# A change to a kernel

A Trainium2 kernel in raw Bass. Each change is traced through the code before it is run; then its result is given, and at the end why.

## The inputs

From the reference program:

~~~python
kernel_name = 'mk_lm_tower_d1_tok_ids1024_r4_fb086f'
~~~

The reference program's inputs, by name, type and shape:

~~~text
x: int32 [8, 1024]
L0_tok_token_table: float32 [12500, 128]
L0_tok_op_table: float32 [10, 128]
L0_tok_var_table: float32 [10, 128]
L0_tok_const_table: float32 [10, 128]
L0_tok_struct_table: float32 [10, 128]
L0_tok_special_table: float32 [12460, 128]
L0_attn_W_Q: float32 [8, 256, 32]
L0_attn_W_K: float32 [8, 256, 32]
L0_attn_W_V: float32 [8, 256, 32]
L0_attn_W_G: float32 [256, 256]
L0_attn_W_O: float32 [256, 256]
L0_attn_gn_weight: float32 [256]
L0_attn_gn_bias: float32 [256]
L0_ffn_rhs: float32 [256, 256]
~~~

## The kernel

This version passes the check below. Parts that the changes do not touch are left out, as marked.

~~~python
from contextlib import ExitStack
import numpy as np
import concourse.bass as bass
from concourse import mybir
P = 128
BATCH, SEQ = 8, 1024
D = 256
HEADS, HD = 8, 32
PT = SEQ // P
TILES = BATCH * PT
KC = D // P
HG = 2
HPG = HEADS // HG
LAST = 4
TAB_CUT = 2
LEAD = 2
HEAD = LAST + 2
EPS = 1e-5
ROUND = 1.5 * 2.0 ** 23
QMAX = 127.0
FLT_MAX = 3.4e38
ALU = mybir.AluOpType
ACT = mybir.ActivationFunctionType
# ... lines 24 to 27 left out
AX = mybir.AxisListType
def live(it, o):
    return not isinstance(it, int) or 0 <= 8 * it + o < TILES
def above(count):
    return not isinstance(count, int) or count > 0
def in_reg(eng, count):
    return count if isinstance(count, int) else eng.to_reg(count)
def slots(eng, slot):
    for o in range(HEAD):
        slot(0, o)
    with eng.Fori(0, BATCH - 1) as it:
        for o in range(HEAD, HEAD + PT):
            slot(it, o)
    for o in range(TILES - PT + HEAD, TILES + LAST):
        slot(0, o)
def build(nc, ids, table, cos_t, sin_t, w_nat, w_rev, w_g, w_o, gn, rhs, ident_d, mean_d, out):
    with ExitStack() as ctx:
        def sb(name, shape, dt=F32):
            return ctx.enter_context(nc.sbuf_tensor(name, shape, dt))
        def psum(name, shape, dt=F32):
            return ctx.enter_context(nc.psum_tensor(name, shape, dt))
        def sem(name):
            return ctx.enter_context(nc.semaphore(name))
# ... lines 51 to 56 left out
        bank_o = psum("bank_o", [P, 2, D])
        ps_var = bank_kv[:, D:]
        ps_xt = ps_s[0][:, 0:KC, :].rearrange("p c n -> p (c n)")
        ps_qt = ps_s[1][:, 0:KC, :].rearrange("p c n -> p (c n)")
        ps_kv, ps_yt = bank_kv[:, 0:HG * HD], bank_y[:, :]
        ps_out, ps_acc = bank_o[:, 0, :], bank_o[:, 1, :]
# ... lines 63 to 76 left out
        head_mean = sb("head_mean", [P, P])
        ones = sb("ones", [P, P])
        eps_col = sb("eps_col", [P, 1])
# ... lines 80 to 90 left out
        h0 = sb("h0", [P, PT, D])
# ... lines 92 to 104 left out
        vg_sb = sb("vg_sb", [P, 4, 2, D])
# ... lines 106 to 110 left out
        qbd = sb("qbd", [P, 4, HG, HPG, P])
        kT = sb("kT", [P, 2, HG, P])
        sT = sb("sT", [P, 2, HG, HPG, P])
        state = sb("state", [P, 2, HG, HD])
        y2 = sb("y2", [P, D])
        ln_var = sb("ln_var", [P, D])
        y_rstd = sb("y_rstd", [P, HG, P])
        y_scaled = sb("y_scaled", [P, HG, P])
        zT = sb("zT", [P, 2, HG, P])
        zT_hi = sb("zT_hi", [P, HG, P], F32R)
        zT_lo = sb("zT_lo", [P, HG, P], F32R)
        wo_hi = sb("wo_hi", [P, KC, D], F32R)
        wo_lo = sb("wo_lo", [P, KC, D], F32R)
        h2 = sb("h2", [P, 2, D])
        stats2 = sb("stats2", [P, 6])
        mv2 = sb("mv2", [P, 2])
        ve2 = sb("ve2", [P, 1])
        rstd2 = sb("rstd2", [P, 1])
        x2 = sb("x2", [P, D])
        amax = sb("amax", [P, 1])
        x2_scale = sb("x2_scale", [P, 2])
        x2_inv = sb("x2_inv", [P, 1])
        q_cut = sb("q_cut", [P, D])
        q_big = sb("q_big", [P, D])
        qT = sb("qT", [P, KC, P], BF16)
        deq = sb("deq", [P, 2, D])
# ... lines 137 to 141 left out
        setup_dve = sem("setup_dve")
# ... lines 143 to 174 left out
        s_masked = [sem(f"s_masked{g}") for g in range(HG)]
        kv_done = sem("kv_done")
        state_done = sem("state_done")
        y_done = sem("y_done")
        y2_done = sem("y2_done")
        var_done = sem("var_done")
        ln_done = sem("ln_done")
        y_rstd_done = sem("y_rstd_done")
        y_scaled_done = sem("y_scaled_done")
        z_done = sem("z_done")
        z_hi_done = sem("z_hi_done")
        z_lo_done = sem("z_lo_done")
        out_done = sem("out_done")
        h2_done = sem("h2_done")
        stats2_done = sem("stats2_done")
        mv2_done = sem("mv2_done")
        ve2_done = sem("ve2_done")
        rstd2_done = sem("rstd2_done")
        x2_done = sem("x2_done")
        amax_done = sem("amax_done")
        scale_done = sem("scale_done")
        inv_done = sem("inv_done")
        cut_done = sem("cut_done")
        q_done = sem("q_done")
        qt_done = sem("qt_done")
        qt_copied = sem("qt_copied")
        acc_done = sem("acc_done")
        deq_done = sem("deq_done")
        res_done = sem("res_done")
        LOADS, LATE_LOADS = 4, 4
# ... lines 205 to 217 left out
            def slot(it, o):
                f = o - LAST
                if live(it, f):
                    sp.wait_ge(res_done, 8 * it + f + 1)
                    sp.dma_start(out[bass.ds((8 * it + f) * P, P), :], res[:, f % PT, :])\
                      .then_inc(stored[f % PT], 16)
# ... lines 224 to 244 left out
            def norm1(it, a):
                pool.wait_ge(mv1_done, 8 * it + a + 1)
                if above(8 * it + a):
                    pool.wait_ge(rstd1_done, 8 * it + a)
                nc.gpsimd.tensor_tensor(ve1[:, :], mv1[:, 1:2], pool_eps[:, :], ALU.add)\
                  .then_inc(ve1_done, 1)
                pool.wait_ge(ve1_done, 8 * it + a + 1)
                if above(8 * it + a):
                    pool.wait_ge(xhat_done, 8 * it + a)
                nc.gpsimd.tensor_tensor(rstd1[:, :], ve1[:, :], neg_half[:, :], ALU.pow)\
                  .then_inc(rstd1_done, 1)
            def slot(it, o):
                if live(it, o + LEAD):
                    gather(it, o + LEAD)
                b, c, d, e, f = o, o - 1, o - 2, o - 3, o - LAST
                if live(it, e):
                    pool.wait_ge(z_hi_done, 8 * it + e + 1)
                    if above(8 * it + e):
                        pool.wait_ge(out_done, 8 * it + e)
                    nc.gpsimd.tensor_tensor(zT_lo[:, :, :], zT[:, e % 2, :, :], zT_hi[:, :, :].bitcast(F32),
                                            ALU.subtract).then_inc(z_lo_done, 1)
                if live(it, o + 1):
                    norm1(it, o + 1)
                if live(it, b):
                    pool.wait_ge(rot_done, 8 * it + b + 1)
                    nc.gpsimd.tensor_tensor(qk_rot[:, b % 2, :], rot_a[:, :], rot_b[:, :], ALU.add)\
                      .then_inc(rot_added, 1)
                if live(it, e):
                    pool.wait_ge(mv2_done, 8 * it + e + 1)
                    if above(8 * it + e):
                        pool.wait_ge(rstd2_done, 8 * it + e)
                    nc.gpsimd.tensor_tensor(ve2[:, :], mv2[:, 1:2], pool_eps[:, :], ALU.add)\
                      .then_inc(ve2_done, 1)
                    pool.wait_ge(ve2_done, 8 * it + e + 1)
                    if above(8 * it + e):
                        pool.wait_ge(x2_done, 8 * it + e)
                    nc.gpsimd.tensor_tensor(rstd2[:, :], ve2[:, :], neg_half[:, :], ALU.pow)\
                      .then_inc(rstd2_done, 1)
                if live(it, f):
                    pool.wait_ge(deq_done, 8 * it + f + 1)
                    if live(it, f - 2):
                        pool.wait_ge(stored[(f - 2) % PT], 16 * (it + (f - 2) // PT + 1))
                    nc.gpsimd.tensor_tensor(res[:, f % PT, :], deq[:, f % 2, :], h2[:, f % 2, :],
                                            ALU.add).then_inc(res_done, 1)
                if live(it, c):
                    for g in range(HG):
                        copied = in_reg(pool, 8 * it + c + 1)
                        pool.wait_ge(setup_pool, 1)
                        pool.wait_ge(s_copied[g], copied)
                        sg = sT[:, c % 2, g, :, :]
                        nc.gpsimd.affine_select(out=sg, in_=sg, compare_op=ALU.is_ge, fill=0.0,
                                                base=0 if g == 0 else 1 - P, pattern=[[0, HPG], [1, P]],
                                                channel_multiplier=-1 if g == 0 else 1)\
                          .then_inc(s_masked[g], 1)
# ... lines 299 to 305 left out
        def _(dve):
            n = [0]
            def next_step():
                n[0] += 1
                return n[0]
            def pairs(x):
                return x.rearrange("p (h s e) -> p h s e", s=2, e=HD // 2)
            def swapped(x):
                return pairs(x)[:, :, ::-1, :]
            def layer_stats1(it, a):
                dve.wait_ge(gathered[a % PT], 16 * (it + a // PT) + 16)
                if above(8 * it + a):
                    dve.wait_ge(mv1_done, 8 * it + a)
                nc.vector.bn_stats(stats1[:, :], h0[:, a % PT, :]).then_inc(stats1_done, 1)
            def layer_aggr1(it, a):
                ready, read = in_reg(dve, 8 * it + a + 1), in_reg(dve, 8 * it + a)
                dve.wait_ge(setup_dve, 1)
                dve.wait_ge(stats1_done, ready)
                if above(read):
                    dve.wait_ge(ve1_done, read)
                    dve.wait_ge(xhat_done, read)
                nc.vector.bn_aggr(mv1[:, :], stats1[:, :]).then_inc(mv1_done, 1)
            def normalise1(it, a):
                dve.wait_ge(rstd1_done, 8 * it + a + 1)
                if above(8 * it + a):
                    dve.wait_ge(xt_done, 8 * it + a)
                nc.vector.tensor_scalar(xhat[:, :], h0[:, a % PT, :], mv1[:, 0:1], rstd1[:, :],
                                        ALU.subtract, ALU.mult).then_inc(xhat_done, 1)
            rhs_t = bank_o[:, :, :].rearrange("p m (c n) -> p m c n", n=P)
            def quantise_rhs():
                dve.wait_ge(setup_pe, 1)
                for m in range(2):
                    nc.vector.tensor_reduce(rq_amax[:, m:m + 1], rhs_t[:, m, :, :], AX.XY, ALU.max,
                                            apply_absolute_value=True).then_inc(setup_dve, 1)
                    dve.wait_ge(setup_dve, next_step())
                nc.vector.tensor_scalar(rq_scale[:, :], rq_amax[:, :], 1e-12, 1.0 / QMAX, ALU.max, ALU.mult).then_inc(setup_dve, 1)
                dve.wait_ge(setup_dve, next_step())
                nc.vector.reciprocal(rq_inv[:, :], rq_scale[:, :]).then_inc(setup_dve, 1)
                dve.wait_ge(setup_dve, next_step())
                for m in range(2):
                    rt = rq_t[:, m, :]
                    nc.vector.tensor_scalar(rt, rhs_t[:, m, :, :].rearrange("p a b -> p (a b)"),
                                            rq_inv[:, m:m + 1], QMAX, ALU.mult, ALU.min).then_inc(setup_dve, 1)
                    dve.wait_ge(setup_dve, next_step())
                    nc.vector.tensor_scalar(rt, rt, -QMAX, ROUND, ALU.max, ALU.add).then_inc(setup_dve, 1)
                    dve.wait_ge(setup_dve, next_step())
                    nc.vector.tensor_scalar(rt, rt, ROUND, None, ALU.subtract).then_inc(setup_dve, 1)
                    dve.wait_ge(setup_dve, next_step())
                    nc.vector.tensor_scalar(rq_row[:, m, :], ones[:, :], rq_scale[:, m:m + 1], None, ALU.mult).then_inc(setup_dve, 1)
                    dve.wait_ge(setup_dve, next_step())
                marks["quantised"] = n[0]
            def fetch_rhs():
                dve.wait_ge(setup_pe, 2)
                for c in range(KC):
                    nc.vector.tensor_copy(rhs_q[:, c, :], rhs_t[:, c, :, :].rearrange("p a b -> p (a b)")).then_inc(setup_dve, 1)
                    dve.wait_ge(setup_dve, next_step())
                nc.vector.tensor_copy(rhs_scale[:, :], ps_yt).then_inc(setup_dve, 1)
                dve.wait_ge(setup_dve, next_step())
                marks["all"] = n[0]
            def low_part(it, a):
                dve.wait_ge(xt_copied, 8 * it + a + 1)
                if above(8 * it + a - 1):
                    dve.wait_ge(g_done, 8 * it + a - 1)
                nc.vector.tensor_tensor(xT_lo[:, a % 2, :, :], xT[:, a % 2, :, :],
                                        xT_hi[:, a % 2, :, :].bitcast(F32), ALU.subtract).then_inc(lo_done, 1)
# ... lines 371 to 399 left out
            def scale_y(it, d):
                dve.wait_ge(y_rstd_done, 8 * it + d + 1)
                if above(8 * it + d):
                    dve.wait_ge(z_done, 8 * it + d)
                for g in range(HG):
                    ins = nc.vector.scalar_tensor_tensor(y_scaled[:, g, :], ps_yt[:, g * P:g * P + P],
                                                         gn_sb[:, g:g + 1], y_rstd[:, g, :],
                                                         ALU.mult, ALU.mult)
                ins.then_inc(y_scaled_done, 1)
            def gate_y(it, d):
                dve.wait_ge(y_scaled_done, 8 * it + d + 1)
                if above(8 * it + d - 1):
                    dve.wait_ge(z_lo_done, 8 * it + d - 1)
                for g in range(HG):
                    ins = nc.vector.scalar_tensor_tensor(zT[:, d % 2, g, :], y_scaled[:, g, :],
                                                         gn_sb[:, 2 + g:3 + g], gate[:, d % 4, g, :],
                                                         ALU.add, ALU.mult)
                ins.then_inc(z_done, 1)
            def slot(it, o):
                a, b, c, d, e, f = o + 1, o, o - 1, o - 2, o - 3, o - LAST
                t = 8 * it
                if o == 1:
                    fetch_rhs()
                if o == 2:
                    dve.wait_ge(loaded_tab[1], 32)
                    dve.wait_ge(loaded_late, 16 * LATE_LOADS)
                    dve.wait_ge(setup_act, 3)
                    nc.vector.tensor_tensor(wo_lo[:, :, :], wo_sb[:, :, :], wo_hi[:, :, :].bitcast(F32),
                                            ALU.subtract).then_inc(setup_dve, 1)
                if live(it, a):
                    layer_stats1(it, a)
# ... lines 431 to 446 left out
                if live(it, b):
# ... lines 448 to 450 left out
                    nc.vector.tensor_tensor(pairs(rot_b[:, D + P:]), swapped(bank_rev[:, 0:P]),
                                            pairs(sin_sb[:, b % PT, D + P:]), ALU.mult).then_inc(rot_done, 1)
                if live(it, e):
                    dve.wait_ge(out_done, t + e + 1)
                    if above(t + e - 1):
                        dve.wait_ge(res_done, t + e - 1)
                    nc.vector.tensor_tensor(h2[:, e % 2, :], ps_out, h0[:, e % PT, :], ALU.add)\
                      .then_inc(h2_done, 1)
                if live(it, e):
                    dve.wait_ge(h2_done, t + e + 1)
                    if above(t + e):
                        dve.wait_ge(mv2_done, t + e)
                    nc.vector.bn_stats(stats2[:, :], h2[:, e % 2, :]).then_inc(stats2_done, 1)
                if live(it, a):
                    normalise1(it, a)
                if live(it, e):
                    ready, read = in_reg(dve, t + e + 1), in_reg(dve, t + e)
                    dve.wait_ge(setup_dve, 1)
                    dve.wait_ge(stats2_done, ready)
                    if above(read):
                        dve.wait_ge(x2_done, read)
                    nc.vector.bn_aggr(mv2[:, :], stats2[:, :]).then_inc(mv2_done, 1)
                if live(it, c):
                    dve.wait_ge(sig_done, t + c + 1)
                    if above(t + c - 3):
                        dve.wait_ge(z_done, t + c - 3)
                    nc.vector.tensor_tensor(gate[:, c % 4, :, :].rearrange("p g n -> p (g n)"), vg_sb[:, c % 4, 1, :],
                                            sig[:, :], ALU.mult).then_inc(gate_done, 1)
                if live(it, f):
                    dve.wait_ge(acc_done, t + f + 1)
                    if above(t + f - 1):
                        dve.wait_ge(res_done, t + f - 1)
                    nc.vector.scalar_tensor_tensor(deq[:, f % 2, :], ps_acc, x2_scale[:, f % 2:f % 2 + 1],
                                                   rhs_scale[:, :], ALU.mult, ALU.mult).then_inc(deq_done, 1)
                drain = o > TILES
                if live(it, d) and drain:
                    scale_y(it, d)
                    gate_y(it, d)
                if live(it, e):
                    dve.wait_ge(rstd2_done, t + e + 1)
                    if above(t + e):
                        dve.wait_ge(cut_done, t + e)
                    nc.vector.tensor_scalar(x2[:, :], h2[:, e % 2, :], mv2[:, 0:1], rstd2[:, :],
                                            ALU.subtract, ALU.mult).then_inc(x2_done, 1)
                if live(it, e):
                    dve.wait_ge(x2_done, t + e + 1)
                    if above(t + e):
                        dve.wait_ge(scale_done, t + e)
                    nc.vector.tensor_reduce(amax[:, :], x2[:, :], AX.X, ALU.max,
                                            apply_absolute_value=True).then_inc(amax_done, 1)
                if live(it, e):
                    dve.wait_ge(amax_done, t + e + 1)
                    if above(t + e - 1):
                        dve.wait_ge(deq_done, t + e - 1)
                    nc.vector.tensor_scalar(x2_scale[:, e % 2:e % 2 + 1], amax[:, :], 1e-12, 1.0 / QMAX,
                                            ALU.max, ALU.mult).then_inc(scale_done, 1)
                    dve.wait_ge(scale_done, t + e + 1)
                    if above(t + e):
                        dve.wait_ge(cut_done, t + e)
                    nc.vector.reciprocal(x2_inv[:, :], x2_scale[:, e % 2:e % 2 + 1]).then_inc(inv_done, 1)
                if live(it, d) and not drain:
                    scale_y(it, d)
                if live(it, a):
                    low_part(it, a)
                if live(it, d) and not drain:
                    gate_y(it, d)
                if live(it, e):
                    dve.wait_ge(inv_done, t + e + 1)
                    if above(t + e):
                        dve.wait_ge(q_done, t + e)
                    nc.vector.tensor_scalar(q_cut[:, :], x2[:, :], x2_inv[:, :], QMAX, ALU.mult, ALU.min)\
                      .then_inc(cut_done, 1)
                if live(it, c) and c % PT < PT - 1:
                    u = 7 * (it + c // PT) + c % PT
                    dve.wait_ge(kv_done, u + 1)
                    if above(t + c):
                        dve.wait_ge(y_done, t + c)
                    new = state[:, (c + 1) % 2, :, :].rearrange("p g n -> p (g n)")
                    if c % PT == 0:
                        nc.vector.tensor_copy(new, ps_kv).then_inc(state_done, 1)
                    else:
                        if above(u):
                            dve.wait_ge(state_done, u)
                        nc.vector.tensor_tensor(new, ps_kv, state[:, c % 2, :, :].rearrange("p g n -> p (g n)"),
                                                ALU.add).then_inc(state_done, 1)
                if live(it, e):
                    dve.wait_ge(cut_done, t + e + 1)
                    if above(t + e):
                        dve.wait_ge(qt_done, t + e)
                    nc.vector.tensor_scalar(q_big[:, :], q_cut[:, :], -QMAX, ROUND, ALU.max, ALU.add)\
                      .then_inc(q_done, 1)
            low_part(0, 0)
            quantise_rhs()
            dve.wait_ge(loaded_tab[0], 32)
            slots(dve, slot)
        @block.tensor
        def _(pe):
            rhs_t = bank_o[:, :, :].rearrange("p m (c n) -> p m c n", n=P)
            def transpose_rhs():
                pe.wait_ge(loaded_late, 16 * LATE_LOADS)
                for m in range(2):
                    for c in range(KC):
                        ins = pe.transpose(rhs_t[:, m, c, :], rhs_sb[:, c, m * P:m * P + P], ident[:, :])
                ins.then_inc(setup_pe, 1)
            def return_rhs():
                pe.wait_ge(setup_dve, marks["quantised"])
                for c in range(KC):
                    for m in range(2):
                        pe.transpose(rhs_t[:, c, m, :], rq_t[:, m, c * P:c * P + P], ident[:, :])
                for m in range(2):
                    ins = pe.transpose(ps_yt[:, m * P:m * P + P], rq_row[:, m, :], ident[:, :])
                ins.then_inc(setup_pe, 1)
            pe.wait_ge(loaded, 16 * LOADS)
            pe.wait_ge(setup_dve, marks["cleared"])
            def transpose_x(it, a):
                pe.wait_ge(xhat_done, 8 * it + a + 1)
                if above(8 * it + a - 1):
                    pe.wait_ge(s_copied[0], 8 * it + a - 1)
                for c in range(KC):
                    ins = pe.transpose(ps_xt[:, c * P:c * P + P], xhat[:, c * P:c * P + P], ident[:, :])
                ins.then_inc(xt_done, 1)
            def transpose_q(it, d, f):
                pe.wait_ge(q_done, 8 * it + f + 1)
                if live(it, d):
                    pe.wait_ge(s_copied[1], 8 * it + d + 1)
                for k in range(KC):
                    ins = pe.transpose(ps_qt[:, k * P:k * P + P], q_big[:, k * P:k * P + P], ident[:, :])
                ins.then_inc(qt_done, 1)
            def slot(it, o):
                a, b, c, d, e, f = o + 1, o, o - 1, o - 2, o - 3, o - LAST
                t = 8 * it
                if o == 2:
                    pe.wait_ge(setup_dve, marks["all"] + 1)
                if live(it, b):
                    pe.wait_ge(hi_done, t + b + 1)
# ... lines 586 to 611 left out
                    return_rhs()
                if early:
                    transpose_x(it, a)
                drain = o >= TILES
                if live(it, f) and not drain:
                    transpose_q(it, d, f)
                if live(it, e):
                    pe.wait_ge(z_hi_done, t + e + 1)
                    if above(t + e - 1):
                        pe.wait_ge(deq_done, t + e - 1)
                    for n, w in enumerate((wo_hi, wo_lo)):
                        for k in range(KC):
                            pe.matmul(ps_out, zT_hi[:, k, :], w[:, k, :], start=(n + k == 0), stop=False)
                    pe.wait_ge(z_lo_done, t + e + 1)
                    for k in range(KC):
                        ins = pe.matmul(ps_out, zT_lo[:, k, :], wo_hi[:, k, :], start=False, stop=(k == KC - 1))
                    ins.then_inc(out_done, 1)
                if live(it, f) and drain:
                    transpose_q(it, d, f)
                if live(it, d):
                    if above(t + d):
                        pe.wait_ge(y_scaled_done, t + d)
                    if d % PT:
                        pe.wait_ge(state_done, 7 * (it + d // PT) + d % PT)
                    for g in range(HG):
                        pe.wait_ge(s_masked[g], t + d + 1)
                        for h in range(HPG):
                            rows = slice(h * HD, h * HD + HD)
                            ins = pe.matmul(ps_yt[rows, g * P:g * P + P],
                                            vg_sb[:, d % 4, 0, g * P + h * HD:g * P + h * HD + HD],
                                            sT[:, d % 2, g, h, :], start=True, stop=d % PT == 0)
                        if d % PT:
                            for h in range(HPG):
                                rows = slice(h * HD, h * HD + HD)
                                ins = pe.matmul(ps_yt[rows, g * P:g * P + P], state[:, d % 2, g, :],
                                                qbd[:, d % 4, g, h, :], start=False, stop=True)
                    ins.then_inc(y_done, 1)
                if live(it, c):
                    pe.wait_ge(qkt_copied, t + c + 1)
                    if live(it, b):
                        pe.wait_ge(xt_copied, t + b + 1)
                    if above(t + c - 2):
                        pe.wait_ge(qt_copied, t + c - 2)
                    for step in range(P // 32):
                        for g in range(HG):
# ... lines 657 to 660 left out
                            if first + 32 == P:
                                ins.then_inc(s_done[g], 1)
                if live(it, f):
                    pe.wait_ge(qt_copied, t + f + 1)
                    if live(it, e):
                        pe.wait_ge(h2_done, t + e + 1)
                    for k in range(KC):
                        ins = pe.matmul(ps_acc, qT[:, k, :], rhs_q[:, k, :], start=(k == 0), stop=(k == KC - 1))
                    ins.then_inc(acc_done, 1)
                if live(it, d):
                    pe.wait_ge(y2_done, t + d + 1)
                    pe.wait_ge(state_done, 7 * (it + d // PT) + min(d % PT, PT - 2) + 1)
                    pe.matmul(ps_var, head_mean[:, :], y2[:, :], start=True, stop=True).then_inc(var_done, 1)
                if live(it, b):
                    pe.wait_ge(rot_added, t + b + 1)
                    if above(t + b):
# ... lines 677 to 708 left out
        def _(act):
# ... lines 710 to 712 left out
            def fetch_q(it, f):
                act.wait_ge(qt_done, 8 * it + f + 1)
                if above(8 * it + f):
                    act.wait_ge(acc_done, 8 * it + f)
                nc.scalar.activation(qT[:, :, :].rearrange("p c n -> p (c n)"), ps_qt, ACT.Copy,
                                     bias=-ROUND).then_inc(qt_copied, 1)
            def copy_xt(it, a):
                act.wait_ge(xt_done, 8 * it + a + 1)
                if above(8 * it + a - 1):
                    act.wait_ge(g_done, 8 * it + a - 1)
                nc.scalar.copy(xT_hi[:, a % 2, :, :], ps_s[0][:, 0:KC, :]).then_inc(hi_done, 1)
                nc.scalar.copy(xT[:, a % 2, :, :], ps_s[0][:, 0:KC, :]).then_inc(xt_copied, 1)
                act.wait_ge(hi_done, 8 * it + a + 1)
                nc.scalar.copy(xr_hi[:, a % 2, :, :], xT_hi[:, a % 2, :, ::-1].bitcast(F32)).then_inc(hi_reversed, 1)
            def reverse_low(it, a):
                act.wait_ge(lo_done, 8 * it + a + 1)
                nc.scalar.copy(xr_lo[:, a % 2, :, :], xT_lo[:, a % 2, :, ::-1].bitcast(F32)).then_inc(lo_reversed, 1)
            def slot(it, o):
                a, b, c, d, e, f = o + 1, o, o - 1, o - 2, o - 3, o - LAST
                t = 8 * it
                if o == 1:
                    act.wait_ge(loaded_late, 16 * LATE_LOADS)
                    nc.scalar.copy(wo_hi[:, :, :], wo_sb[:, :, :]).then_inc(setup_act, 1)
                if live(it, c):
                    act.wait_ge(g_done, t + c + 1)
# ... lines 738 to 744 left out
                if live(it, b):
                    reverse_low(it, b)
                if live(it, e):
                    act.wait_ge(z_done, t + e + 1)
                    if above(t + e):
                        act.wait_ge(out_done, t + e)
                    nc.scalar.copy(zT_hi[:, :, :], zT[:, e % 2, :, :]).then_inc(z_hi_done, 1)
                if live(it, c):
                    act.wait_ge(qkt_done, t + c + 1)
                    if above(t + c - 3):
                        act.wait_ge(y_done, t + c - 3)
                    for h in range(HPG):
                        rows = slice(h * HD, h * HD + HD)
# ... lines 758 to 760 left out
                    if above(t + c - 1):
                        act.wait_ge(s_done[1], t + c - 1)
                    nc.scalar.copy(kT[:, c % 2, :, :], ps_qkt[:, 2:4, :]).then_inc(qkt_copied, 1)
                if live(it, f) and not live(it, c):
                    fetch_q(it, f)
                if live(it, b):
                    act.wait_ge(rot_done, t + b + 1)
                    if above(t + b - 3):
                        act.wait_ge(y_done, t + b - 3)
                    nc.scalar.copy(vg_sb[:, b % 4, 0, 0:P], bank_nat[:, D + P:])
                    nc.scalar.copy(vg_sb[:, b % 4, 0, P:], bank_rev[:, P:D]).then_inc(v_copied, 1)
                if live(it, c):
                    act.wait_ge(g_den_done, t + c + 1)
                    if above(t + c):
                        act.wait_ge(sig_done, t + c)
                    nc.scalar.activation(g_log[:, :], g_den[:, :], ACT.Ln).then_inc(g_log_done, 1)
                    act.wait_ge(g_log_done, t + c + 1)
                    if above(t + c):
                        act.wait_ge(gate_done, t + c)
                    nc.scalar.activation(sig[:, :], g_log[:, :], ACT.Exp, scale=-1.0).then_inc(sig_done, 1)
                if live(it, d):
                    act.wait_ge(y_done, t + d + 1)
                    if above(t + d):
                        act.wait_ge(var_done, t + d)
                    nc.scalar.activation(y2[:, :], ps_yt, ACT.Square).then_inc(y2_done, 1)
                def copy_scores(g):
                    act.wait_ge(s_done[g], t + c + 1)
                    if above(t + c - 1):
                        act.wait_ge(y_done, t + c - 1)
                    nc.scalar.copy(sT[:, c % 2, g, :, :], ps_s[g][:, :, :]).then_inc(s_copied[g], 1)
                if live(it, c):
                    copy_scores(0)
                if live(it, d):
                    act.wait_ge(var_done, t + d + 1)
                    if above(t + d):
                        act.wait_ge(y_rstd_done, t + d)
                    nc.scalar.activation(ln_var[:, :], ps_var, ACT.Ln, bias=eps_col[:, :]).then_inc(ln_done, 1)
                if live(it, c):
                    copy_scores(1)
                if live(it, d):
                    act.wait_ge(ln_done, t + d + 1)
                    if above(t + d):
                        act.wait_ge(y_scaled_done, t + d)
                    nc.scalar.activation(y_rstd[:, :, :].rearrange("p g n -> p (g n)"), ln_var[:, :], ACT.Exp,
                                         scale=-0.5).then_inc(y_rstd_done, 1)
                if live(it, a):
                    copy_xt(it, a)
            act.wait_ge(setup_dve, marks["centred"])
            nc.scalar.copy(w_nat_hi[:, :, :], w_nat_sb[:, :, :]).then_inc(setup_act, 1)
            nc.scalar.copy(w_rev_hi[:, :, :], w_rev_sb[:, :, :]).then_inc(setup_act, 1)
            copy_xt(0, 0)
            act.wait_ge(setup_pool, 6)
# ... lines 813 to 830 left out
    def lay(x):
        x = x.reshape(PT, P, 2 * D).transpose(1, 0, 2).copy()
        x[:, :, D + P:] = x[::-1, :, D + P:]
        return x.astype(f)
    return lay(cos_t), lay(sin_t)
def kernel(x, L0_tok_token_table, L0_tok_op_table, L0_tok_var_table, L0_tok_const_table, L0_tok_struct_table,
# ... lines 837 to 840 left out
    def arr(a):
        return np.asarray(a)
    def rows(w):
        return np.ascontiguousarray(w.reshape(KC, P, -1).transpose(1, 0, 2))
    def heads(w, pairs):
        w = arr(w).transpose(1, 0, 2)
        if pairs:
            w = w.reshape(D, HEADS, HD // 2, 2).transpose(0, 1, 3, 2)
        return w.reshape(D, HEADS * HD)
# ... lines 850 to 869 left out
    args = [nc.dram_tensor(f"in_{n}", a.shape, mybir.dt.from_np(a.dtype), kind="ExternalInput").ap()
            for n, a in arrays.items()]
    out = nc.dram_tensor("out", (TILES * P, D), F32, kind="ExternalOutput").ap()
# ... lines 873 to 876 left out
~~~

## The check

Each version is built for the chip and then run in the instruction-level simulator with its race detector on. The run must end, and the outputs must be finite and agree with the reference within bounds. A version can fail by a data race, a semaphore race, a deadlock, NaN or inf, wrong values, a read of memory that it has not written, or a refusal by the build. The simulator fills memory that was never written with NaN and refuses most reads of bytes that still belong to an earlier tile.

## Change 1, to the kernel above

~~~diff
--- before.py
+++ after.py
@@ -415,9 +415,83 @@
                                                          gn_sb[:, 2 + g:3 + g], gate[:, d % 4, g, :],
                                                          ALU.add, ALU.mult)
                 ins.then_inc(z_done, 1)
+            def residual(it, e):
+                dve.wait_ge(out_done, 8 * it + e + 1)
+                if above(8 * it + e - 1):
+                    dve.wait_ge(res_done, 8 * it + e - 1)
+                nc.vector.tensor_tensor(h2[:, e % 2, :], ps_out, h0[:, e % PT, :], ALU.add)\
+                  .then_inc(h2_done, 1)
+            def layer_stats2(it, e):
+                dve.wait_ge(h2_done, 8 * it + e + 1)
+                if above(8 * it + e):
+                    dve.wait_ge(mv2_done, 8 * it + e)
+                nc.vector.bn_stats(stats2[:, :], h2[:, e % 2, :]).then_inc(stats2_done, 1)
+            def layer_aggr2(it, e):
+                ready, read = in_reg(dve, 8 * it + e + 1), in_reg(dve, 8 * it + e)
+                dve.wait_ge(setup_dve, 1)
+                dve.wait_ge(stats2_done, ready)
+                if above(read):
+                    dve.wait_ge(x2_done, read)
+                nc.vector.bn_aggr(mv2[:, :], stats2[:, :]).then_inc(mv2_done, 1)
+            def normalise2(it, e):
+                dve.wait_ge(rstd2_done, 8 * it + e + 1)
+                if above(8 * it + e):
+                    dve.wait_ge(cut_done, 8 * it + e)
+                nc.vector.tensor_scalar(x2[:, :], h2[:, e % 2, :], mv2[:, 0:1], rstd2[:, :],
+                                        ALU.subtract, ALU.mult).then_inc(x2_done, 1)
+            def row_maximum(it, e):
+                dve.wait_ge(x2_done, 8 * it + e + 1)
+                if above(8 * it + e):
+                    dve.wait_ge(scale_done, 8 * it + e)
+                nc.vector.tensor_reduce(amax[:, :], x2[:, :], AX.X, ALU.max,
+                                        apply_absolute_value=True).then_inc(amax_done, 1)
+            def row_scale(it, e):
+                dve.wait_ge(amax_done, 8 * it + e + 1)
+                if above(8 * it + e - 1):
+                    dve.wait_ge(deq_done, 8 * it + e - 1)
+                nc.vector.tensor_scalar(x2_scale[:, e % 2:e % 2 + 1], amax[:, :], 1e-12, 1.0 / QMAX,
+                                        ALU.max, ALU.mult).then_inc(scale_done, 1)
+                dve.wait_ge(scale_done, 8 * it + e + 1)
+                if above(8 * it + e):
+                    dve.wait_ge(cut_done, 8 * it + e)
+                nc.vector.reciprocal(x2_inv[:, :], x2_scale[:, e % 2:e % 2 + 1]).then_inc(inv_done, 1)
+            def cut_q(it, e):
+                dve.wait_ge(inv_done, 8 * it + e + 1)
+                if above(8 * it + e):
+                    dve.wait_ge(q_done, 8 * it + e)
+                nc.vector.tensor_scalar(q_cut[:, :], x2[:, :], x2_inv[:, :], QMAX, ALU.mult, ALU.min)\
+                  .then_inc(cut_done, 1)
+            def round_q(it, e):
+                dve.wait_ge(cut_done, 8 * it + e + 1)
+                if above(8 * it + e):
+                    dve.wait_ge(qt_done, 8 * it + e)
+                nc.vector.tensor_scalar(q_big[:, :], q_cut[:, :], -QMAX, ROUND, ALU.max, ALU.add)\
+                  .then_inc(q_done, 1)
+            def dequantise(it, f):
+                dve.wait_ge(acc_done, 8 * it + f + 1)
+                if above(8 * it + f - 1):
+                    dve.wait_ge(res_done, 8 * it + f - 1)
+                nc.vector.scalar_tensor_tensor(deq[:, f % 2, :], ps_acc, x2_scale[:, f % 2:f % 2 + 1],
+                                               rhs_scale[:, :], ALU.mult, ALU.mult).then_inc(deq_done, 1)
             def slot(it, o):
                 a, b, c, d, e, f = o + 1, o, o - 1, o - 2, o - 3, o - LAST
                 t = 8 * it
+                if o > TILES:
+                    if live(it, e):
+                        residual(it, e)
+                        layer_stats2(it, e)
+                        layer_aggr2(it, e)
+                    if live(it, d):
+                        scale_y(it, d)
+                        gate_y(it, d)
+                    if live(it, e):
+                        normalise2(it, e)
+                        row_maximum(it, e)
+                        row_scale(it, e)
+                        cut_q(it, e)
+                        round_q(it, e)
+                    dequantise(it, f)
+                    return
                 if o == 1:
                     fetch_rhs()
                 if o == 2:
@@ -451,25 +525,13 @@
                     nc.vector.tensor_tensor(pairs(rot_b[:, D + P:]), swapped(bank_rev[:, 0:P]),
                                             pairs(sin_sb[:, b % PT, D + P:]), ALU.mult).then_inc(rot_done, 1)
                 if live(it, e):
-                    dve.wait_ge(out_done, t + e + 1)
-                    if above(t + e - 1):
-                        dve.wait_ge(res_done, t + e - 1)
-                    nc.vector.tensor_tensor(h2[:, e % 2, :], ps_out, h0[:, e % PT, :], ALU.add)\
-                      .then_inc(h2_done, 1)
-                if live(it, e):
-                    dve.wait_ge(h2_done, t + e + 1)
-                    if above(t + e):
-                        dve.wait_ge(mv2_done, t + e)
-                    nc.vector.bn_stats(stats2[:, :], h2[:, e % 2, :]).then_inc(stats2_done, 1)
+                    residual(it, e)
+                if live(it, e):
+                    layer_stats2(it, e)
                 if live(it, a):
                     normalise1(it, a)
                 if live(it, e):
-                    ready, read = in_reg(dve, t + e + 1), in_reg(dve, t + e)
-                    dve.wait_ge(setup_dve, 1)
-                    dve.wait_ge(stats2_done, ready)
-                    if above(read):
-                        dve.wait_ge(x2_done, read)
-                    nc.vector.bn_aggr(mv2[:, :], stats2[:, :]).then_inc(mv2_done, 1)
+                    layer_aggr2(it, e)
                 if live(it, c):
                     dve.wait_ge(sig_done, t + c + 1)
                     if above(t + c - 3):
@@ -477,49 +539,21 @@
                     nc.vector.tensor_tensor(gate[:, c % 4, :, :].rearrange("p g n -> p (g n)"), vg_sb[:, c % 4, 1, :],
                                             sig[:, :], ALU.mult).then_inc(gate_done, 1)
                 if live(it, f):
-                    dve.wait_ge(acc_done, t + f + 1)
-                    if above(t + f - 1):
-                        dve.wait_ge(res_done, t + f - 1)
-                    nc.vector.scalar_tensor_tensor(deq[:, f % 2, :], ps_acc, x2_scale[:, f % 2:f % 2 + 1],
-                                                   rhs_scale[:, :], ALU.mult, ALU.mult).then_inc(deq_done, 1)
-                drain = o > TILES
-                if live(it, d) and drain:
-                    scale_y(it, d)
-                    gate_y(it, d)
-                if live(it, e):
-                    dve.wait_ge(rstd2_done, t + e + 1)
-                    if above(t + e):
-                        dve.wait_ge(cut_done, t + e)
-                    nc.vector.tensor_scalar(x2[:, :], h2[:, e % 2, :], mv2[:, 0:1], rstd2[:, :],
-                                            ALU.subtract, ALU.mult).then_inc(x2_done, 1)
-                if live(it, e):
-                    dve.wait_ge(x2_done, t + e + 1)
-                    if above(t + e):
-                        dve.wait_ge(scale_done, t + e)
-                    nc.vector.tensor_reduce(amax[:, :], x2[:, :], AX.X, ALU.max,
-                                            apply_absolute_value=True).then_inc(amax_done, 1)
-                if live(it, e):
-                    dve.wait_ge(amax_done, t + e + 1)
-                    if above(t + e - 1):
-                        dve.wait_ge(deq_done, t + e - 1)
-                    nc.vector.tensor_scalar(x2_scale[:, e % 2:e % 2 + 1], amax[:, :], 1e-12, 1.0 / QMAX,
-                                            ALU.max, ALU.mult).then_inc(scale_done, 1)
-                    dve.wait_ge(scale_done, t + e + 1)
-                    if above(t + e):
-                        dve.wait_ge(cut_done, t + e)
-                    nc.vector.reciprocal(x2_inv[:, :], x2_scale[:, e % 2:e % 2 + 1]).then_inc(inv_done, 1)
-                if live(it, d) and not drain:
+                    dequantise(it, f)
+                if live(it, e):
+                    normalise2(it, e)
+                if live(it, e):
+                    row_maximum(it, e)
+                if live(it, e):
+                    row_scale(it, e)
+                if live(it, d):
                     scale_y(it, d)
                 if live(it, a):
                     low_part(it, a)
-                if live(it, d) and not drain:
+                if live(it, d):
                     gate_y(it, d)
                 if live(it, e):
-                    dve.wait_ge(inv_done, t + e + 1)
-                    if above(t + e):
-                        dve.wait_ge(q_done, t + e)
-                    nc.vector.tensor_scalar(q_cut[:, :], x2[:, :], x2_inv[:, :], QMAX, ALU.mult, ALU.min)\
-                      .then_inc(cut_done, 1)
+                    cut_q(it, e)
                 if live(it, c) and c % PT < PT - 1:
                     u = 7 * (it + c // PT) + c % PT
                     dve.wait_ge(kv_done, u + 1)
@@ -534,11 +568,7 @@
                         nc.vector.tensor_tensor(new, ps_kv, state[:, c % 2, :, :].rearrange("p g n -> p (g n)"),
                                                 ALU.add).then_inc(state_done, 1)
                 if live(it, e):
-                    dve.wait_ge(cut_done, t + e + 1)
-                    if above(t + e):
-                        dve.wait_ge(qt_done, t + e)
-                    nc.vector.tensor_scalar(q_big[:, :], q_cut[:, :], -QMAX, ROUND, ALU.max, ALU.add)\
-                      .then_inc(q_done, 1)
+                    round_q(it, e)
             low_part(0, 0)
             quantise_rhs()
             dve.wait_ge(loaded_tab[0], 32)
@@ -576,9 +606,59 @@
                 for k in range(KC):
                     ins = pe.transpose(ps_qt[:, k * P:k * P + P], q_big[:, k * P:k * P + P], ident[:, :])
                 ins.then_inc(qt_done, 1)
+            def output(it, e):
+                pe.wait_ge(z_hi_done, 8 * it + e + 1)
+                if above(8 * it + e - 1):
+                    pe.wait_ge(deq_done, 8 * it + e - 1)
+                for n, w in enumerate((wo_hi, wo_lo)):
+                    for k in range(KC):
+                        pe.matmul(ps_out, zT_hi[:, k, :], w[:, k, :], start=(n + k == 0), stop=False)
+                pe.wait_ge(z_lo_done, 8 * it + e + 1)
+                for k in range(KC):
+                    ins = pe.matmul(ps_out, zT_lo[:, k, :], wo_hi[:, k, :], start=False, stop=(k == KC - 1))
+                ins.then_inc(out_done, 1)
+            def retention(it, d):
+                if above(8 * it + d):
+                    pe.wait_ge(y_scaled_done, 8 * it + d)
+                if d % PT:
+                    pe.wait_ge(state_done, 7 * (it + d // PT) + d % PT)
+                for g in range(HG):
+                    pe.wait_ge(s_masked[g], 8 * it + d + 1)
+                    for h in range(HPG):
+                        rows = slice(h * HD, h * HD + HD)
+                        ins = pe.matmul(ps_yt[rows, g * P:g * P + P],
+                                        vg_sb[:, d % 4, 0, g * P + h * HD:g * P + h * HD + HD],
+                                        sT[:, d % 2, g, h, :], start=True, stop=d % PT == 0)
+                    if d % PT:
+                        for h in range(HPG):
+                            rows = slice(h * HD, h * HD + HD)
+                            ins = pe.matmul(ps_yt[rows, g * P:g * P + P], state[:, d % 2, g, :],
+                                            qbd[:, d % 4, g, h, :], start=False, stop=True)
+                ins.then_inc(y_done, 1)
+            def int8_product(it, e, f):
+                pe.wait_ge(qt_copied, 8 * it + f + 1)
+                if live(it, e):
+                    pe.wait_ge(h2_done, 8 * it + e + 1)
+                for k in range(KC):
+                    ins = pe.matmul(ps_acc, qT[:, k, :], rhs_q[:, k, :], start=(k == 0), stop=(k == KC - 1))
+                ins.then_inc(acc_done, 1)
+            def variance(it, d):
+                pe.wait_ge(y2_done, 8 * it + d + 1)
+                pe.wait_ge(state_done, 7 * (it + d // PT) + min(d % PT, PT - 2) + 1)
+                pe.matmul(ps_var, head_mean[:, :], y2[:, :], start=True, stop=True).then_inc(var_done, 1)
             def slot(it, o):
                 a, b, c, d, e, f = o + 1, o, o - 1, o - 2, o - 3, o - LAST
                 t = 8 * it
+                if o > TILES:
+                    if live(it, d):
+                        retention(it, d)
+                    if live(it, e):
+                        output(it, e)
+                    if live(it, d):
+                        variance(it, d)
+                    transpose_q(it, d, f)
+                    int8_product(it, e, f)
+                    return
                 if o == 2:
                     pe.wait_ge(setup_dve, marks["all"] + 1)
                 if live(it, b):
@@ -612,40 +692,12 @@
                     return_rhs()
                 if early:
                     transpose_x(it, a)
-                drain = o >= TILES
-                if live(it, f) and not drain:
+                if live(it, f):
                     transpose_q(it, d, f)
                 if live(it, e):
-                    pe.wait_ge(z_hi_done, t + e + 1)
-                    if above(t + e - 1):
-                        pe.wait_ge(deq_done, t + e - 1)
-                    for n, w in enumerate((wo_hi, wo_lo)):
-                        for k in range(KC):
-                            pe.matmul(ps_out, zT_hi[:, k, :], w[:, k, :], start=(n + k == 0), stop=False)
-                    pe.wait_ge(z_lo_done, t + e + 1)
-                    for k in range(KC):
-                        ins = pe.matmul(ps_out, zT_lo[:, k, :], wo_hi[:, k, :], start=False, stop=(k == KC - 1))
-                    ins.then_inc(out_done, 1)
-                if live(it, f) and drain:
-                    transpose_q(it, d, f)
+                    output(it, e)
                 if live(it, d):
-                    if above(t + d):
-                        pe.wait_ge(y_scaled_done, t + d)
-                    if d % PT:
-                        pe.wait_ge(state_done, 7 * (it + d // PT) + d % PT)
-                    for g in range(HG):
-                        pe.wait_ge(s_masked[g], t + d + 1)
-                        for h in range(HPG):
-                            rows = slice(h * HD, h * HD + HD)
-                            ins = pe.matmul(ps_yt[rows, g * P:g * P + P],
-                                            vg_sb[:, d % 4, 0, g * P + h * HD:g * P + h * HD + HD],
-                                            sT[:, d % 2, g, h, :], start=True, stop=d % PT == 0)
-                        if d % PT:
-                            for h in range(HPG):
-                                rows = slice(h * HD, h * HD + HD)
-                                ins = pe.matmul(ps_yt[rows, g * P:g * P + P], state[:, d % 2, g, :],
-                                                qbd[:, d % 4, g, h, :], start=False, stop=True)
-                    ins.then_inc(y_done, 1)
+                    retention(it, d)
                 if live(it, c):
                     pe.wait_ge(qkt_copied, t + c + 1)
                     if live(it, b):
@@ -661,16 +713,9 @@
                             if first + 32 == P:
                                 ins.then_inc(s_done[g], 1)
                 if live(it, f):
-                    pe.wait_ge(qt_copied, t + f + 1)
-                    if live(it, e):
-                        pe.wait_ge(h2_done, t + e + 1)
-                    for k in range(KC):
-                        ins = pe.matmul(ps_acc, qT[:, k, :], rhs_q[:, k, :], start=(k == 0), stop=(k == KC - 1))
-                    ins.then_inc(acc_done, 1)
+                    int8_product(it, e, f)
                 if live(it, d):
-                    pe.wait_ge(y2_done, t + d + 1)
-                    pe.wait_ge(state_done, 7 * (it + d // PT) + min(d % PT, PT - 2) + 1)
-                    pe.matmul(ps_var, head_mean[:, :], y2[:, :], start=True, stop=True).then_inc(var_done, 1)
+                    variance(it, d)
                 if live(it, b):
                     pe.wait_ge(rot_added, t + b + 1)
                     if above(t + b):
@@ -727,9 +772,39 @@
             def reverse_low(it, a):
                 act.wait_ge(lo_done, 8 * it + a + 1)
                 nc.scalar.copy(xr_lo[:, a % 2, :, :], xT_lo[:, a % 2, :, ::-1].bitcast(F32)).then_inc(lo_reversed, 1)
+            def output_high(it, e):
+                act.wait_ge(z_done, 8 * it + e + 1)
+                if above(8 * it + e):
+                    act.wait_ge(out_done, 8 * it + e)
+                nc.scalar.copy(zT_hi[:, :, :], zT[:, e % 2, :, :]).then_inc(z_hi_done, 1)
+            def square_y(it, d):
+                act.wait_ge(y_done, 8 * it + d + 1)
+                if above(8 * it + d):
+                    act.wait_ge(var_done, 8 * it + d)
+                nc.scalar.activation(y2[:, :], ps_yt, ACT.Square).then_inc(y2_done, 1)
+            def log_var(it, d):
+                act.wait_ge(var_done, 8 * it + d + 1)
+                if above(8 * it + d):
+                    act.wait_ge(y_rstd_done, 8 * it + d)
+                nc.scalar.activation(ln_var[:, :], ps_var, ACT.Ln, bias=eps_col[:, :]).then_inc(ln_done, 1)
+            def y_scale(it, d):
+                act.wait_ge(ln_done, 8 * it + d + 1)
+                if above(8 * it + d):
+                    act.wait_ge(y_scaled_done, 8 * it + d)
+                nc.scalar.activation(y_rstd[:, :, :].rearrange("p g n -> p (g n)"), ln_var[:, :], ACT.Exp,
+                                     scale=-0.5).then_inc(y_rstd_done, 1)
             def slot(it, o):
                 a, b, c, d, e, f = o + 1, o, o - 1, o - 2, o - 3, o - LAST
                 t = 8 * it
+                if o > TILES:
+                    if live(it, e):
+                        output_high(it, e)
+                    if live(it, d):
+                        square_y(it, d)
+                        log_var(it, d)
+                        y_scale(it, d)
+                    fetch_q(it, f)
+                    return
                 if o == 1:
                     act.wait_ge(loaded_late, 16 * LATE_LOADS)
                     nc.scalar.copy(wo_hi[:, :, :], wo_sb[:, :, :]).then_inc(setup_act, 1)
@@ -745,10 +820,7 @@
                 if live(it, b):
                     reverse_low(it, b)
                 if live(it, e):
-                    act.wait_ge(z_done, t + e + 1)
-                    if above(t + e):
-                        act.wait_ge(out_done, t + e)
-                    nc.scalar.copy(zT_hi[:, :, :], zT[:, e % 2, :, :]).then_inc(z_hi_done, 1)
+                    output_high(it, e)
                 if live(it, c):
                     act.wait_ge(qkt_done, t + c + 1)
                     if above(t + c - 3):
@@ -779,10 +851,7 @@
                         act.wait_ge(gate_done, t + c)
                     nc.scalar.activation(sig[:, :], g_log[:, :], ACT.Exp, scale=-1.0).then_inc(sig_done, 1)
                 if live(it, d):
-                    act.wait_ge(y_done, t + d + 1)
-                    if above(t + d):
-                        act.wait_ge(var_done, t + d)
-                    nc.scalar.activation(y2[:, :], ps_yt, ACT.Square).then_inc(y2_done, 1)
+                    square_y(it, d)
                 def copy_scores(g):
                     act.wait_ge(s_done[g], t + c + 1)
                     if above(t + c - 1):
@@ -791,18 +860,11 @@
                 if live(it, c):
                     copy_scores(0)
                 if live(it, d):
-                    act.wait_ge(var_done, t + d + 1)
-                    if above(t + d):
-                        act.wait_ge(y_rstd_done, t + d)
-                    nc.scalar.activation(ln_var[:, :], ps_var, ACT.Ln, bias=eps_col[:, :]).then_inc(ln_done, 1)
+                    log_var(it, d)
                 if live(it, c):
                     copy_scores(1)
                 if live(it, d):
-                    act.wait_ge(ln_done, t + d + 1)
-                    if above(t + d):
-                        act.wait_ge(y_scaled_done, t + d)
-                    nc.scalar.activation(y_rstd[:, :, :].rearrange("p g n -> p (g n)"), ln_var[:, :], ACT.Exp,
-                                         scale=-0.5).then_inc(y_rstd_done, 1)
+                    y_scale(it, d)
                 if live(it, a):
                     copy_xt(it, a)
             act.wait_ge(setup_dve, marks["centred"])
~~~

### Trace

1. Hunks in order.
- DVE helpers: `residual`, `layer_stats2`, `layer_aggr2`, `normalise2`, `row_maximum`, `row_scale`, `cut_q`, `round_q`, `dequantise`. They touch h0, h2, stats2, mv2, rstd2, x2, amax, x2_scale, x2_inv, q_cut, q_big, deq, rhs_scale, both halves of bank_o, and their semaphores.
- DVE `slot`: an early branch for `o > TILES`, ending in `dequantise(it, f)` and `return`. Elsewhere inline blocks become calls and `drain` goes.
- PE helpers `output`, `retention`, `int8_product`, `variance` (bank_o, bank_y, bank_kv). The `o > TILES` branch runs retention, output, variance, transpose_q, int8_product. `drain = o >= TILES` goes, so slot 64 transposes q before the output product.
- ACT helpers `output_high`, `square_y`, `log_var`, `y_scale`. The `o > TILES` branch runs them, then `fetch_q`.
- No buffer, dtype or shape is added. The Pool and SP slots are unchanged.

2. Which trips take the branch? `slots` runs o = 0..5, then the loop with o = 6..13, then o = 62..67. In the loop o never exceeds 13, so `o > TILES` holds only at 65, 66 and 67, with it = 0. At 65: d=63, e=62, f=61 live. At 66: e=63, f=62. At 67: f=63 only. Tiles a, b, c (66/65/64 and up) are dead, so printed blocks guarded by them are skipped rightly. The guards of some left-out lines are not visible. `if o == 1` and `if o == 2` do not apply. The unconditional `dequantise`, `transpose_q`, `int8_product` and `fetch_q` have f live in all three slots.

3. A middle trip: it=3, o=8 gives e=5, f=4. The called helpers compute `8 * it + e + 1` = 30, the former `t + e + 1`. The DVE order there is unchanged: `dequantise` before `normalise2`. Nothing changes in the first slots either.

4. Slot 64 on PE. `transpose_q(0, 62, 60)` now precedes `output(0, 61)`. It waits for q_done 61 (round_q of 60, DVE slot 63) and s_copied[1] 63 (ACT slot 63). Neither needs output 61, so no cycle arises. Score products of c=63 write ps_s[1] after `qt_copied, t + c - 2` = 61, so the copy of tile 60 is out. This closes.

5. Could slot 65 deadlock? PE retention 63 needs y_scaled_done 63, state_done 56 and s_masked 64, all from slot 64 or earlier. Output 62 needs z_hi_done 63 (ACT's first item, fed by gate_y 62 in DVE slot 64), z_lo_done 63 (Pool's first item) and deq_done 61 (slot 64). Variance 63 needs y2_done 64, from ACT after y_done 64. Transpose 61 needs q_done 62, from slot 64. ACT's `fetch_q` 61 follows y_scale 63, whose var_done 64 PE has already given. `int8_product` 61 needs qt_copied 62 and h2_done 63. DVE round_q 62 needs qt_done 62, and dequantise 61 needs acc_done 62. Normalise2 62 needs rstd2_done 63; Pool reaches it after mv2_done 63, and only then waits for deq_done 62. No cycle.

6. Slot 66: residual 63 waits for res_done 62, the sum of tile 61, which needs deq_done 62 from the end of DVE slot 65. Output 63 waits for deq_done 62 as well. ACT `output_high` 63 needs z_done 64, from DVE slot 65. Round_q 63 needs qt_done 63, from PE slot 66. These finish. Slot 67 needs q_done 64, qt_done 64, qt_copied 64 and acc_done 64 in turn. It ends too.

7. Is x2_scale harmed by the late dequantise? Row_scale 63 writes column 1, last read by dequantise 61; its wait `deq_done, 8 * it + e - 1` = 62 covers that read. Dequantise 62 reads column 0, which row_scale 62 wrote, and no tile 64 overwrites it. For deq[0], dequantise 62 waits for res_done 61, so Pool has read tile 60. Closed.

8. Is ps_var overwritten under log_var 62? Variance 63 waits for y2_done 64. ACT issues square_y 63 after y_scale 62, which waited for ln_done 63, so the read of ps_var was complete. Closed. For ps_yt, retention 63 waits for y_scaled_done 63, and scale_y 62 followed ACT's square and log of that tile.

9. bank_o: `bank_o[P, 2, D]` fp32 is 2 x 256 x 4 = 2048 bytes, one bank with ps_out and ps_acc in it. Who protects ps_acc from the next int8 product while DVE still reads it? `int8_product` waits only for qt_copied, and for h2_done if e is live. Normally `output`, earlier on PE, waits `deq_done, 8 * it + e - 1`, which equals f of the previous slot plus 1.
- Slot 65, product 61: output 62 waited for deq_done 61, so dequantise 60 is done.
- Slot 66, product 62: output 63 waited for deq_done 62, so dequantise 61 is done.
- Slot 67, product 63: e = 64 is dead, so neither the `output` wait nor `pe.wait_ge(h2_done, ...)` exists. Some other chain must order it after dequantise 62.

10. That chain is followed backwards. Product 63 waits for qt_copied 64. `fetch_q(0, 63)` waits for qt_done 64 and acc_done 63, both PE increments. `transpose_q(0, 65, 63)` waits for q_done 64; s_copied is skipped because d = 65 is dead. q_done 64 comes from `round_q(0, 63)` in DVE slot 66. Before the change, slot 66 ran the scalar_tensor_tensor on ps_acc for f=62 before `normalise2`, `cut_q` and `round_q` of 63. DVE is strict FIFO, as the Trainium skill's TensorE page states, so q_done 64 also stood for the end of that read.

11. Now slot 66 on DVE ends `round_q(it, e)` and then `dequantise(it, f)`. The increment to q_done 64 precedes the read `ps_acc` by dequantise 62. PE can then transpose, ACT copies, and PE starts `pe.matmul(ps_acc, ... start=(k == 0))` for tile 63 with no wait on deq_done 63. Does the read itself close it? Its own wait, `acc_done` 63, is a lower bound met by product 62; it holds DVE but never PE. Pool's res 62 and SP's store follow deq_done and are not awaited by PE in slot 67. So the read of tile 62's accumulator and the write of tile 63's are unordered. They share bytes as well as bank. The PSUM page of the Trainium skill treats a TensorE write beside a VectorE read in one bank and quadrant as a collision and asks for a semaphore guard by bank.

12. Remaining places: zT[1] rewritten by gate_y 63 waits for z_lo_done 62; zT_hi for out_done; q_big for qt_done; ps_qt for tile 62 follows product 61, which waited for qt_copied 62. h2[1] in residual 63 waits for res_done 62. All closed.

13. Weighing: no deadlock was found, and the likely timing may even give right values, since dequantise 62 directly follows round_q 63 while PE and ACT need two steps. The missing order on ps_acc between slot 66's dequantise and slot 67's product exists on every schedule, so the race detector should report a data race on bank_o near the end of the run.

Verdict before the run: it fails with a data race (chance of passing: 6 in 100).

### Result

The version failed with a data race.

~~~text
PsumBankConflict: PSUM bank conflict (core 0): PE WRITE(bank_o) and the earlier DVE READ(bank_o) both use PSUM bank 7, partitions 0-31, and nothing orders them: the earlier instruction is DVE instruction #1619 and engine PE is only synchronized with DVE instructions through #1618.
Prior Instruction I-1990 : DVE TensorScalarPtr wait:S[res_done]>=61 out=[dt.float32@deq_set:[[512, 128], [1, 256]]] in=[dt.float32@bank_o_set+256:[[512, 128], [1, 256]], dt.float32@x2_scale_set:[[2, 128], [1, 1]], dt.float32@rhs_scale_set:[[256, 128], [1, 256]]] op0=AluOpType.mult reverse0=False op1=AluOpType.mult reverse1=False apply_transpose=False is_tensor_scalar_addr=False is_scalar_tensor_tensor=True is_tensor_tensor_scan=False negate_second_output=False  update:S[deq_done]++1
Current Instruction I-3566 :  PE Matmult wait:S[qt_copied]>=64 out=[dt.float32@bank_o_set+256:[[512, 128], [1, 256]]] in=[dt.bfloat16@rhs_q_set:[[512, 128], [1, 256]], dt.bfloat16@qT_set:[[256, 128], [1, 128]]] start_tensor_calc=True stop_tensor_calc=False tile_size=(128, 128) tile_position=(0, 0) 
~~~

## Trying a fix

Steps 9 to 11 found it: DVE #1619 (`res_done` >= 61) is tile 62's `dequantise`; I-3566 (`qt_copied` >= 64) is tile 63's first int8 matmul. PE must wait for `deq_done` 63. An `else` in `int8_product` supplies it only in slot 67; elsewhere `output` already waits.

~~~diff
--- before.py
+++ after.py
@@ -640,4 +640,6 @@
                 if live(it, e):
                     pe.wait_ge(h2_done, 8 * it + e + 1)
+                else:
+                    pe.wait_ge(deq_done, 8 * it + f)
                 for k in range(KC):
                     ins = pe.matmul(ps_acc, qT[:, k, :], rhs_q[:, k, :], start=(k == 0), stop=(k == KC - 1))
~~~

The `else` is emitted only at `e` = 64, `f` = 63, with the constant 63. The 63rd `deq_done` ends DVE slot 66 and needs only `acc_done` 63 and `res_done` 61, both available before PE's slot 67 product, so no cycle appears. The 64th increment follows the product it guards, so the count stays ordered. Products 61 and 62 keep their guard in `output`. The remaining risk is a second fault in left-out lines, which the first report could have hidden. Chance of passing: 93 in 100.

The patched version passed the check.

The run confirms that a wait for `deq_done` 63 closes the report, without a deadlock (not run on a chip). It cures the fault and gives up only the illegal overlap of product 63 with `dequantise` 62. Two corrections: `output` has no `deq_done` wait in slot 4, where `above(t + e - 1)` is false and no tile's read precedes; `dequantise` 62 "needs only" two counts, yet also queues behind `round_q` 63.

## Why change 1 failed

The rule comes from the message and the PSUM page of the Trainium skill: a TensorE write and a VectorE read of one bank and quadrant need a semaphore order. In the passing kernel the dequantise stood before the rounding in DVE's queue, so `q_done` covered it. On a chip nothing guarantees the order; the read likely ends during PE's transposes and ACT's copy, so harm is possible but unsettled (not run).

The trace in hindsight. The trace's forecast was right, and by the real cause. Steps 9 to 11 decided it, and the message bears them out. Step 4 closes `ps_qt` for tile 60 through `qt_copied` 61, while the place of that slot's `fetch_q` call lies in left-out lines. The patched version's pass fits the finding of steps 5 and 6 that the new order has no cycle. Step 13's estimate that timing may give right values stays open (not run).

To carry over. When a change reorders one engine's instructions, list the reads and writes that a later semaphore increment covered only by queue position, and recheck that each is still ordered in every slot, the first and last included, where dead-tile guards remove other waits.
